# A change to a kernel

A Trainium2 kernel in raw Bass. Each change is traced through the code before it is run; then its result is given, and at the end why.

## The inputs

From the reference program:

~~~python
kernel_name = 'mk_sandwich_d1_jaxref_r8_4c7486'
_drawn_inputs = setup_inputs
def setup_inputs(seed: int=0):
    np.random.seed(seed)
    _w = jnp.asarray
    def _L0_attn_setup():
        import jax, jax.numpy as jnp
        import numpy as np
        Bsz, L, D, N = (2, 256, 128, 16)
        LN_EPS = 1e-05
        key = jax.random.key(seed)
        ks = jax.random.split(key, 5)
        A_log = -jnp.broadcast_to(jnp.log(jnp.arange(1, N + 1, dtype=jnp.float32))[None, :], (D, N))
        return {'x': jax.random.normal(ks[0], (Bsz, L, D), jnp.float32), 'W_dt': jax.random.normal(ks[1], (D, D), jnp.float32) * 0.02, 'b_dt': jnp.zeros((D,), jnp.float32), 'W_B': jax.random.normal(ks[2], (N, D), jnp.float32) * 0.02, 'W_C': jax.random.normal(ks[3], (N, D), jnp.float32) * 0.02, 'D_param': jnp.ones((D,), jnp.float32), 'A_log': A_log, 'gamma': jnp.ones((D,), jnp.float32), 'beta': jnp.zeros((D,), jnp.float32)}
    _L0_attn_in = _L0_attn_setup()
    def _L0_ffn_setup():
        import jax, jax.numpy as jnp
        import numpy as np
        B, S, D, H, E = (2, 256, 128, 512, 8)
        TOP_K = 2
        key = jax.random.key(seed)
        ks = jax.random.split(key, 5)
        scale = 0.02
        return {'x': jax.random.normal(ks[0], (B, S, D), dtype=jnp.float32), 'gate_w': jax.random.normal(ks[1], (D, E), dtype=jnp.float32) * scale, 'gate_b': jnp.zeros((E,), dtype=jnp.float32), 'w1': jax.random.normal(ks[2], (E, D, H), dtype=jnp.float32) * scale, 'b1': jnp.zeros((E, H), dtype=jnp.float32), 'w2': jax.random.normal(ks[3], (E, H, D), dtype=jnp.float32) * scale, 'b2': jnp.zeros((E, D), dtype=jnp.float32)}
    _L0_ffn_in = _L0_ffn_setup()
    _d = {'L0_attn_x': _L0_attn_in['x'], 'L0_attn_W_dt': _L0_attn_in['W_dt'], 'L0_attn_b_dt': _L0_attn_in['b_dt'], 'L0_attn_W_B': _L0_attn_in['W_B'], 'L0_attn_W_C': _L0_attn_in['W_C'], 'L0_attn_D_param': _L0_attn_in['D_param'], 'L0_attn_A_log': _L0_attn_in['A_log'], 'L0_attn_gamma': _L0_attn_in['gamma'], 'L0_attn_beta': _L0_attn_in['beta'], 'L0_ffn_gate_w': _L0_ffn_in['gate_w'], 'L0_ffn_gate_b': _L0_ffn_in['gate_b'], 'L0_ffn_w1': _L0_ffn_in['w1'], 'L0_ffn_b1': _L0_ffn_in['b1'], 'L0_ffn_w2': _L0_ffn_in['w2'], 'L0_ffn_b2': _L0_ffn_in['b2']}
    _x0 = _d['L0_attn_x']
    _d['L0_attn_x'] = jax.random.normal(jax.random.fold_in(jax.random.key(seed), 1), (8, 512, 128), dtype=_x0.dtype)
    del _x0
    return _d
def setup_inputs(seed=0):
    import zlib
    import numpy as np
    out = dict(_drawn_inputs(seed))
    spreads = {'L0_attn_b_dt': (0.0, 0.1),
     'L0_attn_D_param': (1.0, 0.2),
     'L0_attn_gamma': (1.0, 0.2),
     'L0_attn_beta': (0.0, 0.1),
     'L0_ffn_gate_b': (0.0, 0.1),
     'L0_ffn_b1': (0.0, 0.1),
     'L0_ffn_b2': (0.0, 0.1)}
    factors = {}
    for name, (base, spread) in spreads.items():
        noise = np.random.default_rng([zlib.crc32(name.encode()), seed]).standard_normal(out[name].shape)
        drawn = base * np.exp(spread * noise) if base else spread * noise
        out[name] = jnp.asarray(drawn.astype(out[name].dtype))
    for name, factor in factors.items():
        out[name] = (out[name] * factor).astype(out[name].dtype)
    return out
~~~

## The kernel

This version passes the check below. Parts that the changes do not touch are left out, as marked.

~~~python
from contextlib import ExitStack
import concourse.bass as bass
from concourse import mybir
F32 = mybir.dt.float32
F32R = mybir.dt.float32r
BF16 = mybir.dt.bfloat16
I32 = mybir.dt.int32
U32 = mybir.dt.uint32
ALU = mybir.AluOpType
ACT = mybir.ActivationFunctionType
AX = mybir.AxisListType
P = 128
EPS = 1e-5
SEQS, T, D, N = 8, 512, 128, 16
E, HID, TOPK = 8, 512, 2
K = T // P
J = P // N
UNITS = D // J
TILES = K * TOPK + E - 1
SLOTS = TILES * P
HC = HID // P
NX = 5
NO = 3
# ... lines 24 to 30 stand in the diff
PLAN = (
# ... lines 32 to 46 stand in the diff
LAST_LAG = max(at + times - 1 for _, at, times in PLAN) // UNITS
def order():
    return [(kind, half - (at + r) // UNITS, r) for half in (0, 1) for u in range(UNITS)
            for kind, at, times in PLAN for r in range(times) if (at + r) % UNITS == u]
def program(nc, x, w_dt_t, w_bc_t, biases, b1, d_param, a_log, gamma, beta, gate_w, gate_b, w1, w2, out):
# ... lines 52 to 57 stand in the diff
        def sb(name, shape, dt=F32):
            return ctx.enter_context(nc.sbuf_tensor(name, shape, dt))
        def bank(name):
            return ctx.enter_context(nc.psum_tensor(name, [P, 512], F32))
# ... lines 62 to 71 stand in the diff
        iota_e = sb("iota_e", [P, K, E])
        restart = sb("restart", [P, E, K])
        iota_ji = sb("iota_ji", [1, TILES * E], I32)
# ... lines 75 to 82 stand in the diff
        skip = sb("skip", [P, D])
        b1_t = sb("b1_t", [P, E * HC])
        gate = sb("gate", [D, E])
# ... lines 86 to 100 left out
        lv = sb("lv", [P, 2, K])
        rs = sb("rs", [P, 2, 2, K])
        u_t = sb("u_t", [P, 2, K, D])
# ... lines 104 to 119 stand in the diff
        ch = sb("ch", [P, NU, T])
        y = sb("y", [P, K, D])
        st_y = sb("st_y", [P, K, 6])
# ... lines 123 to 129 left out
        x1 = sb("x1", [P, SEQS * K, D])
        x2 = sb("x2", [P, 2, K, D])
        yx_t = sb("yx_t", [D, T])
# ... lines 133 to 168 left out
        yg = sb("yg", [P, TOPK, K, D])
        mix = sb("mix", [P, K, D])
        st_m = sb("st_m", [P, K, 6])
# ... lines 172 to 179 stand in the diff
        out_ps = bank("out_ps")
# ... lines 181 to 189 stand in the diff
            tile_hid hid_ready tile_folded hid_t_ready tile_out tile_copied mix_ready mix_stats mix_mom mix_log
            mix_scale out_ready written""".split()
# ... lines 192 to 198 stand in the diff
        stored = [ctx.enter_context(nc.semaphore(f"stored{i}")) for i in range(NO)]
        steps = order()
        def after(eng, sem, n):
            if not (isinstance(n, int) and n <= 0):
                eng.wait_ge(sem, n)
        def alone(eng, *waits):
            for _, n in waits:
                if not isinstance(n, int):
                    eng.compute_val(n)
            eng.wait_ge(s["dve_set"], 1)
            for sem, n in waits:
                after(eng, sem, n)
# ... lines 211 to 217 left out
        def turns(per, b, i):
            return per // 2 * (b - i)
        def tile_seen(b, j, n):
            return TILES * b + (j - n + 1 if j >= n else 0)
        def walk(eng, parts, begun=()):
            def iteration(it, first, last):
                if "begin" in parts:
                    parts["begin"]()
                for kind, c, r in steps:
                    if kind in parts and 2 * first + c >= 0 and 2 * last + c < SEQS and (
                            kind not in ONCE or 2 * last + c == 0) and not (kind in begun and c == last == 0):
                        parts[kind](2 * it + c, c % 2, r)
            ahead = LAST_LAG // 2
            for it in range(ahead):
                iteration(it, it, it)
            with eng.Fori(ahead, SEQS // 2) as it:
                iteration(it, ahead, SEQS // 2 - 1)
            for it in range(SEQS // 2, SEQS // 2 + ahead):
                iteration(it, it, it)
        block = ctx.enter_context(nc.Block())
        @block.sync
        def _(sp):
            def load(b, i, _):
                if isinstance(b, int) and b < 2:
                    return
                alone(sp, (s["skip_ready"], 2 * b - 3))
                sp.dma_start(xs[:, i], x_in[b]).then_inc(x_loaded[i], 16)
            def reload(b, i, _):
                alone(sp, (s["x1_ready"], b))
                sp.dma_start(xr[:], x_in[b]).then_inc(s["x_reloaded"], 16)
            def weights(b, i, c):
                if c + 2 < E:
                    sp.wait_ge(s["w_split_lo"], c + 1)
                    sp.dma_start(w1_f[:, c % 2], w1[c + 2]).then_inc(w1_loaded[c % 2], 16)
            def fill(b, i, _):
                for e in range(2):
                    sp.dma_start(w1_f[:, e], w1[e]).then_inc(w1_loaded[e], 16)
            def weights_2(b, i, _):
                sp.dma_start(w2_f[:].rearrange("p (e c d) -> p e c d", e=E, c=HC),
                             w2.rearrange("e (c p) d -> p e c d", p=P)).then_inc(s["w_ld"], 16)
                sp.wait_ge(s["zero_set"], 1)
                sp.dma_start(mix[:, 0, 0:E], zeros[:, 0:E]).then_inc(s["written"], 16)
# ... lines 260 to 279 stand in the diff
                else:
                    after(sp, s["tile_turned"], tile_seen(b, j, NX))
                sp.dma_start(xt[:, j % NX], slots_in[i][j * P:(j + 1) * P, :]).then_inc(tile_loaded[j % NX], 16)
            def tile_keep(b, i, j):
                if j == 0:
                    alone(sp, (s["results_free"], b), (s["tile_copied"], TILES * b + j + 1))
                else:
                    sp.wait_ge(s["tile_copied"], TILES * b + j + 1)
                sp.dma_start(slots_out[i][j * P:(j + 1) * P, :], ot[:, j % NO]).then_inc(stored[j % NO], 16)
            def result(b, i, _):
                alone(sp, (s["out_ready"], b + 1))
                sp.dma_start(x_out[b], mix[:]).then_inc(s["written"], 16)
            sp.dma_start(xs[:, 0], x_in[0]).then_inc(x_loaded[0], 16)
            for dst, src in ((bias_f[:], biases.rearrange("(p c) -> p c", p=P)), (w_dt[:], w_dt_t), (w_bc[:], w_bc_t),
                             (decay[:], a_log), (gam[:], gamma[:, None]), (bet[:], beta[:, None]),
                             (skip[:], d_param[None, :].to_broadcast([P, D])), (gate[:], gate_w), (b1_t[:], b1),
                             (gate_bias[:], gate_b[None, :].to_broadcast([P, E]))):
                sp.dma_start(dst, src).then_inc(s["small"], 16)
            sp.dma_start(xs[:, 1], x_in[1]).then_inc(x_loaded[1], 16)
            sp.wait_ge(s["bias_split"], 5)
            for r in range(3):
                sp.dma_start(bias_rows[r].rearrange("(p c) -> p c", p=P), bias_parts[:, r]).then_inc(s["bias_out"], 16)
# ... lines 302 to 308 stand in the diff
        def _(pool):
# ... lines 310 to 319 stand in the diff
                          *((loaded, 16 * TILES // NX * (b - 1)) for loaded in tile_loaded))
                for q in (2 * r, 2 * r + 1):
                    nc.gpsimd.indirect_dma_start(
                        out=slots_in[i], out_offset=bass.IndirectOffsetOnAxis(pos[:, i, q:q + 1], 0),
                        in_=x2[:, i, q % K, :], in_offset=None).then_inc(scattered[i], 16)
            def gather(b, i, r):
                if r == 0:
                    alone(pool, (s["results_free"], b + 1), *((done, 16 * TILES // NO * (b + 1)) for done in stored))
# ... lines 328 to 331 left out
            def skip_path(b, i, _):
                pool.wait_ge(s["skip_ready"], 2 * b + 1)
                nc.gpsimd.tensor_tensor(u_t[:, i], u_t[:, i], skip[:, None, :].to_broadcast([P, K, D]),
# ... lines 335 to 349 stand in the diff
            pool.wait_ge(s["pool_set"], 1)
            nc.gpsimd.affine_select(out=ident[:], in_=ident[:], compare_op=ALU.not_equal, fill=1.0, base=0,
# ... lines 352 to 364 stand in the diff
            def rsqrt(src, logs, dst, log_sem, done, n):
                nc.scalar.activation(logs, src, ACT.Ln, bias=eps[:, 0:1]).then_inc(log_sem, 1)
                act.wait_ge(log_sem, n)
                nc.scalar.activation(dst, logs, ACT.Exp, scale=-0.5).then_inc(done, 1)
            def scales(b, i, _):
                act.wait_ge(s["moments"], b + 1)
                nc.scalar.activation(lv[:, 0], mv[:, i, :, 1], ACT.Ln, bias=eps[:, 0:1])
                nc.scalar.activation(lv[:, 1], mv[:, i, :, 1], ACT.Ln, bias=eps[:, 1:2],
                                     scale=1.0 + EPS).then_inc(s["logs"], 1)
                act.wait_ge(s["logs"], b + 1)
                nc.scalar.activation(rs[:, i], lv[:], ACT.Exp, scale=-0.5).then_inc(s["scales"], 1)
            def channels(b, i, _):
                act.wait_ge(s["turned"], b + 1)
# ... lines 378 to 388 stand in the diff
                act.wait_ge(s["sp_abs"], b + 1)
# ... lines 390 to 406 stand in the diff
                                     ACT.Copy).then_inc(s["w_split_hi"], 1)
            def y_copy(b, i, _):
                act.wait_ge(s["reduced"], UNITS * (b + 1))
                after(act, s["logits_ps"], b)
                nc.scalar.activation(yx_t[:], y_ps[:], ACT.Copy).then_inc(s["y_copied"], 1)
            def y_scale(b, i, _):
                act.wait_ge(s["y_mom"], b + 1)
                rsqrt(mv_y[:, :, 1], lv_y[:], rs_y[:], s["y_log"], s["y_scale"], b + 1)
            def x1_scale(b, i, _):
                act.wait_ge(s["x1_mom"], b + 1)
                rsqrt(mv_1[:, :, 1], lv_1[:], rs_1[:], s["x1_log"], s["x1_scale"], b + 1)
            def gate_copy(b, i, _):
                act.wait_ge(s["x2_turned"], b + 1)
                nc.scalar.activation(yx_t[:], misc[:], ACT.Copy).then_inc(s["x2_copied"], 1)
            def gate_exp(b, i, _):
                act.wait_ge(s["route_max"], b + 1)
                nc.scalar.activation(r_exp[:], r_sub[:], ACT.Exp).then_inc(s["route_exp"], 1)
            def tile_turn(b, i, j):
                act.wait_ge(s["tile_turned"], TILES * b + j + 1)
                after(act, s["tile_hid"], TILES * b + j - 1)
                nc.scalar.activation(xt_hi[:, (i + j) % 2], turn[:, 0:P], ACT.Copy).then_inc(s["tile_hi"], 1)
            def tile_up(b, i, j):
                act.wait_ge(s["tile_hid"], TILES * b + j + 1)
                after(act, s["tile_folded"], TILES * b + j - 1)
                nc.scalar.activation(hid[:, (i + j) % 2], hid_ps[:], ACT.Copy).then_inc(s["hid_ready"], 1)
            picked = {}
            def begin():
# ... lines 434 to 436 left out
            def tile_named(b, i, j):
                if j == 0:
                    alone(act, (s["routed"], b + 1))
                picked[i, j] = pick(i, j)
            def tile_copy(b, i, j):
                e = picked[i, j] if (i, j) in picked else pick(i, j)
                act.wait_ge(s["tile_folded"], TILES * b + j + 1)
                after(act, s["tile_out"], TILES * b + j - 1)
# ... lines 445 to 448 left out
            def tile_keep(b, i, j):
                act.wait_ge(s["tile_out"], TILES * b + j + 1)
                after(act, stored[j % NO], 16 * (TILES // NO * b + j // NO))
                nc.scalar.activation(ot[:, j % NO], out_ps[:, 0:D], ACT.Copy).then_inc(s["tile_copied"], 1)
# ... lines 453 to 456 left out
            act.wait_ge(s["dve_set"], 1)
            scales(0, 0, 0)
            act.wait_ge(s["small"], 16 * 10)
# ... lines 460 to 467 stand in the diff
        @block.vector
        def _(dve):
            def moments(src, st_, mv_, n_tiles, st_sem, mv_sem, n):
# ... lines 471 to 473 left out
                alone(dve, (st_sem, n))
# ... lines 475 to 477 left out
            def stats(b, i, _):
                alone(dve, (x_loaded[i], turns(16, b, i) + 16))
                moments(lambda k: xs[:, i, k, :], st, mv[:, i], K, s["stats"], s["moments"], b + 1)
            def norm(b, i, _):
                dve.wait_ge(s["scales"], b + 1)
                after(dve, s["turned"], b - 1)
                for k in range(K):
                    last = nc.vector.tensor_scalar(xn[:, i, k], xs[:, i, k], mv[:, i, k, 0:1], rs[:, i, 1, k:k + 1],
                                                   ALU.subtract, ALU.mult)
                last.then_inc(s["normed"], 1)
            def skip_path(b, i, _):
                for k in range(K):
                    last = nc.vector.tensor_scalar(u_t[:, i, k], xs[:, i, k], mv[:, i, k, 0:1], rs[:, i, 0, k:k + 1],
                                                   ALU.subtract, ALU.mult)
# ... lines 492 to 511 stand in the diff
                dve.wait_ge(s["driven"], n + 1)
                after(dve, s["weighed"], n - NU + 1)
                nc.vector.tensor_tensor_scan(hs[:, r % NU], ab[:, r % 2], bx[:, r % 2], 0.0, ALU.mult,
                                             ALU.add).then_inc(s["scanned"], 1)
            def weights(b, i, c):
                cols = slice(c * HID, (c + 1) * HID)
                dve.wait_ge(s["w_split_hi"], c + 1)
                nc.vector.tensor_tensor(w_lo[:, cols], w1_f[:, c % 2], w_hi[:, cols].bitcast(F32),
                                        ALU.subtract).then_inc(s["w_split_lo"], 1)
            def y_sum(b, i, _):
                dve.wait_ge(s["y_turned"], b + 1)
                dve.wait_ge(s["skip_ready"], 2 * b + 2)
                nc.vector.tensor_tensor(y[:], turn[:].rearrange("p (k d) -> p k d", k=K), u_t[:, i],
                                        ALU.add).then_inc(s["y_ready"], 1)
                alone(dve, (s["y_ready"], b + 1))
                moments(lambda k: y[:, k, :], st_y, mv_y, K, s["y_stats"], s["y_mom"], b + 1)
            def y_norm(b, i, _):
                dve.wait_ge(s["y_scale"], b + 1)
                for k in range(K):
                    last = nc.vector.tensor_scalar(y[:, k], y[:, k], mv_y[:, k, 0:1], rs_y[:, k:k + 1],
                                                   ALU.subtract, ALU.mult)
# ... lines 533 to 535 left out
                nc.vector.tensor_tensor(x1[:, bass.ds(K * b, K), :], y[:], xr[:], ALU.add).then_inc(s["x1_ready"], 1)
            def x1_stats(b, i, _):
                alone(dve, (s["x1_ready"], b + 1))
                moments(lambda k: x1[:, bass.ds(K * b + k, 1), :], st_1, mv_1, K, s["x1_stats"], s["x1_mom"], b + 1)
            def x1_norm(b, i, _):
                dve.wait_ge(s["x1_scale"], b + 1)
                after(dve, scattered[i], turns(16 * TOPK * K, b, i))
# ... lines 543 to 549 left out
            def gate_max(b, i, _):
                dve.wait_ge(s["logits_ps"], b + 1)
                nc.vector.tensor_tensor(logit[:], misc[:, 0:K * E].rearrange("p (k e) -> p k e", k=K),
                                        gate_bias[:, None, :].to_broadcast([P, K, E]), ALU.add).then_inc(s["logits_ready"], 1)
                dve.wait_ge(s["logits_ready"], b + 1)
                nc.vector.tensor_reduce(r_max[:], logit[:], AX.X, ALU.max).then_inc(s["max_ready"], 1)
                dve.wait_ge(s["max_ready"], b + 1)
                nc.vector.tensor_tensor(r_sub[:], logit[:], by_tile(r_max), ALU.subtract).then_inc(s["route_max"], 1)
# ... lines 558 to 571 left out
            def second(b, i, _):
# ... lines 573 to 577 left out
                nc.vector.tensor_tensor(mask[:], hot[:, 0], hot[:, 1], ALU.add).then_inc(s["mask_ready"], 1)
            def starts(b, i, _):
# ... lines 580 to 592 left out
                nc.vector.tensor_tensor(pos_e[:], misc[:, 0:K * E].rearrange("p (k e) -> p k e", k=K),
                                        pos_b[:].rearrange("p e k -> p k e"), ALU.add).then_inc(s["prefix_used"], 1)
# ... lines 595 to 608 left out
            def tile_turn(b, i, j):
                dve.wait_ge(s["tile_hi"], TILES * b + j + 1)
                nc.vector.tensor_tensor(xt_lo[:, (i + j) % 2], turn[:, 0:P], xt_hi[:, (i + j) % 2].bitcast(F32),
                                        ALU.subtract).then_inc(s["tile_lo"], 1)
            def mix_results(b, i, _):
                dve.wait_ge(gathered[i], turns(16 * TOPK * K, b, i) + 16 * TOPK * K)
                after(dve, s["written"], 16 * (b + 1))
                for k in range(K):
                    last = nc.vector.tensor_scalar(mix[:, k], yg[:, 0, k], weight[:, i, 0, k:k + 1], None, ALU.mult)
                last.then_inc(s["mix_half"], 1)
                dve.wait_ge(s["mix_half"], b + 1)
                for k in range(K):
                    last = nc.vector.scalar_tensor_tensor(out=mix[:, k], in0=yg[:, 1, k], scalar=weight[:, i, 1, k:k + 1],
                                                          in1=mix[:, k], op0=ALU.mult, op1=ALU.add)
                last.then_inc(s["mix_ready"], 1)
            def mix_stats(b, i, _):
                alone(dve, (s["mix_ready"], b + 1))
                moments(lambda k: mix[:, k, :], st_m, mv_m, K, s["mix_stats"], s["mix_mom"], b + 1)
            def result(b, i, _):
                dve.wait_ge(s["mix_scale"], b + 1)
                for k in range(K):
                    last = nc.vector.tensor_scalar(mix[:, k], mix[:, k], mv_m[:, k, 0:1], rs_m[:, k:k + 1],
                                                   ALU.subtract, ALU.mult)
# ... lines 632 to 634 left out
            nc.vector.memset(zeros[:], 0.0).then_inc(s["zero_set"], 1)
# ... lines 636 to 638 left out
            moments(lambda k: xs[:, 0, k, :], st, mv[:, 0], K, s["stats"], s["moments"], 1)
            norm(0, 0, 0)
# ... lines 641 to 643 left out
            nc.vector.tensor_tensor(bias_r[:], bias_f[:], bias_parts[:, 0], ALU.subtract).then_inc(s["bias_split"], 1)
            dve.wait_ge(s["bias_split"], 2)
            nc.vector.tensor_copy(bias_parts[:, 1], bias_r[:]).then_inc(s["bias_split"], 1)
            dve.wait_ge(s["bias_split"], 3)
# ... lines 648 to 660 stand in the diff
                                    ALU.min).then_inc(s["consts"], 1)
            walk(dve, dict(stats=stats, norm=norm, skip=skip_path, dt=dt_gx, rest=rest, drive=drive, scan=scan,
                           weights=weights, y_sum=y_sum, y_norm=y_norm, x1_stats=x1_stats, x1_norm=x1_norm,
                           gate_max=gate_max, softmax=softmax, second=second, starts=starts, slots=slots, tile_turn=tile_turn,
                           mix=mix_results, mix_stats=mix_stats, result=result),
                 begun=("stats", "norm"))
        @block.tensor
# ... lines 668 to 707 stand in the diff
                after(pe, s["tile_lo"], TILES * (b - 1))
                for k in range(K):
                    last = nc.tensor.matmul(turn[:, k * P:(k + 1) * P], yx_t[:, k * P:(k + 1) * P], ident[:], start=True,
                                            stop=True, is_transpose=True)
# ... lines 712 to 718 stand in the diff
                last.then_inc(s["x2_turned"], 1)
            def gate_logits(b, i, _):
                pe.wait_ge(s["x2_copied"], b + 1)
                for k in range(K):
                    last = nc.tensor.matmul(misc[:, k * E:(k + 1) * E], yx_t[:, k * P:(k + 1) * P], gate[:], start=True,
                                            stop=True)
                last.then_inc(s["logits_ps"], 1)
            def count(b, i, _):
                pe.wait_ge(s["mask_ready"], b + 1)
                m = mask[:].rearrange("p k e -> p (k e)")
                nc.tensor.matmul(misc[:, 0:K * E], before[:], m, start=True, stop=True)
                nc.tensor.matmul(misc[:, K * E:2 * K * E], ones[:], m, start=True, stop=True).then_inc(s["prefix_ready"], 1)
            def tile_turn(b, i, j):
                pe.wait_ge(tile_loaded[j % NX], 16 * (TILES // NX * b + j // NX + 1))
                after(pe, s["tile_lo"], TILES * b + j)
                if j == 0:
                    after(pe, s["y_ready"], min(b + 2, SEQS) if isinstance(b, int) else b + 2)
                nc.tensor.matmul(turn[:, 0:P], xt[:, j % NX], ident[:], start=True, stop=True,
                                 is_transpose=True).then_inc(s["tile_turned"], 1)
            picked = {}
            def begin():
# ... lines 740 to 742 left out
            def tile_pick(b, i, j):
                if j == 0:
                    alone(pe, (s["routed"], b + 1), (s["w_split_lo"], E), (s["w_ld"], 16))
                picked[i, j] = pick(i, j)
            def tile_up(b, i, j):
# ... lines 748 to 750 left out
                after(pe, s["hid_ready"], TILES * b + j)
# ... lines 752 to 755 left out
            def tile_fold(b, i, j):
                pe.wait_ge(s["hid_ready"], TILES * b + j + 1)
                after(pe, s["hid_t_ready"], TILES * b + j)
                for c in range(HC):
                    last = nc.tensor.matmul(fold_ps[:, c * P:(c + 1) * P], hid[:, (i + j) % 2, c * P:(c + 1) * P], ident[:],
                                            start=True, stop=True, is_transpose=True)
                last.then_inc(s["tile_folded"], 1)
            def tile_down(b, i, j):
                e = picked[i, j] if (i, j) in picked else pick(i, j)
                pe.wait_ge(s["hid_t_ready"], TILES * b + j + 1)
                after(pe, s["tile_copied"], TILES * b + j)
# ... lines 767 to 769 left out
                    last = nc.tensor.matmul(o, hid_t[:, (i + j) % 2, c * P:(c + 1) * P], w2_f[:, bass.ds(e * HC * D + c * D, D)],
                                            start=False, stop=(c == HC - 1))
                last.then_inc(s["tile_out"], 1)
# ... lines 773 to 781 stand in the diff
def kernel(**inputs):
    import numpy as np
    import concourse.bacc as bacc
    from concourse.bass_utils import run_bass_kernel_spmd
    a = {k: np.asarray(v) for k, v in inputs.items()}
# ... lines 787 to 797 stand in the diff
        "gate_b": a["L0_ffn_gate_b"],
        "w1": a["L0_ffn_w1"],
        "w2": a["L0_ffn_w2"],
    }
    arrays = {k: np.ascontiguousarray(v) for k, v in arrays.items()}
    nc = bacc.Bacc("TRN2", target_bir_lowering=False, num_devices=1)
    args = [nc.dram_tensor(k, v.shape, mybir.dt.from_np(v.dtype), kind="ExternalInput").ap() for k, v in arrays.items()]
    out = nc.dram_tensor("out", (SEQS, T, D), F32, kind="ExternalOutput").ap()
# ... lines 806 to 808 left out
~~~

## The check

Each version is built for the chip and then run in the instruction-level simulator with its race detector on. The run must end, and the outputs must be finite and agree with the reference within bounds. A version can fail by a data race, a semaphore race, a deadlock, NaN or inf, wrong values, a read of memory that it has not written, or a refusal by the build. The simulator fills memory that was never written with NaN and refuses most reads of bytes that still belong to an earlier tile.

## Change 1, to the kernel above

~~~diff
--- before.py
+++ after.py
@@ -24,7 +24,8 @@
 assert TILES % NX == 0 and TILES % NO == 0
 TOP_LINKS, SECOND_LINKS, START_LINKS, SLOT_LINKS = 8, 6, 9, 4
 NU = 4
-FOLD_AT = D - J
+CHUNK = UNITS // K
+NC = K
 NBIAS = E * D + D
 BC = NBIAS // P
 BDT_AT = E * D
@@ -32,15 +33,15 @@
     ("rep", UNITS, UNITS), ("turn", 4, 1), ("count", 45, 1), ("y_copy", 35, 1), ("y_sum", 36, 1),
     ("scan", UNITS + 1, UNITS), ("weigh", UNITS + 1, UNITS), ("scales", 3, 1), ("tile_keep", 56, TILES),
     ("decay", UNITS, UNITS), ("tile_turn", 52, TILES), ("drive", UNITS, UNITS), ("tile_load", 50, TILES),
-    ("y_scale", 37, 1), ("x1_scale", 39, 1), ("channels", 4, 1), ("tile_up", 53, TILES), ("states_copy", 7, 1),
-    ("readout_copy", 8, 1), ("gate_copy", 41, 1), ("tile_fold", 54, TILES), ("tile_copy", 54, TILES),
+    ("y_scale", 37, 1), ("x1_scale", 39, 1), ("channels", 4, 1), ("tile_up", 53, TILES), ("states_copy", 5, 1),
+    ("rows_out", 6, 1), ("spread_rows", 7, UNITS - CHUNK + 1), ("gate_copy", 41, 1), ("tile_fold", 54, TILES), ("tile_copy", 54, TILES),
     ("tile_named", 53, TILES), ("load", 0, 1), ("fill", UNITS, 1), ("weights_2", 28, 1), ("clear", 36, 2),
-    ("weights", UNITS + 4, E), ("stats", 2, 1), ("norm", 3, 1), ("softplus", 5, 1), ("dt", 6, 1),
-    ("split", 6, 1), ("rest", 8, 1), ("stack", 9, 1), ("reload", 33, 1), ("skip", 10, 1), ("y_norm", 37, 1),
+    ("weights", UNITS + 4, E), ("stats", 2, 1), ("norm", 3, 1), ("softplus", 6, 1), ("dt", 7, 1),
+    ("rest", 6, 1), ("reload", 33, 1), ("skip", 10, 1), ("y_norm", 37, 1),
     ("x1_norm", 39, 1), ("gate_max", 41, 1), ("x1_stats", 38, 1), ("gate_exp", 42, 1), ("softmax", 42, 1),
     ("second", 43, 1), ("slots", 46, 1), ("mix", 76, 1), ("mix_stats", 77, 1), ("mix_scale", 78, 1),
     ("result", 79, 1), ("reduce", UNITS + 3, UNITS), ("y_turn", 35, 1), ("starts", 45, 1),
-    ("tile_down", 55, TILES), ("delta", 4, 1), ("states", 7, 1), ("readout", 7, 1), ("gate_turn", 40, 1),
+    ("tile_down", 55, TILES), ("states", 4, 1), ("delta", 6, 1), ("gate_turn", 40, 1),
     ("tile_pick", 52, TILES), ("scatter", 46, 4), ("gather", 70, 4), ("gate_logits", 41, 1),
 )
 ONCE = ("fill", "weights", "weights_2", "clear")
@@ -52,6 +53,7 @@
     slots_in = [nc.dram_tensor(f"slots_in{i}", [SLOTS, D], F32, kind="Internal").ap() for i in range(2)]
     slots_out = [nc.dram_tensor(f"slots_out{i}", [SLOTS, D], F32, kind="Internal").ap() for i in range(2)]
     bias_rows = nc.dram_tensor("bias_rows", [3, NBIAS], BF16, kind="Internal").ap()
+    c_dram = [nc.dram_tensor(f"c_dram{i}", [N, T], F32, kind="Internal").ap() for i in range(2)]
     x_in = x.rearrange("b (k p) d -> b p k d", p=P)
     x_out = out.rearrange("b (k p) d -> b p k d", p=P)
     with ExitStack() as ctx:
@@ -62,10 +64,8 @@
         ident = sb("ident", [P, P])
         ones = sb("ones", [P, P])
         before = sb("before", [P, P])
-        spread_f = sb("spread_f", [P, J, N, J])
-        spread = sb("spread", [P, J, P], F32R)
-        fold_f = sb("fold_f", [P, N, J])
-        fold = sb("fold", [P, FOLD_AT + D])
+        choose_f = sb("choose_f", [64, N])
+        choose = sb("choose", [64, N], F32R)
         ones_b = sb("ones_b", [3, 512], BF16)
         iota_i = sb("iota_i", [P, K * E], I32)
         iota_k = sb("iota_k", [P, E * K], I32)
@@ -75,8 +75,7 @@
         iota_j = sb("iota_j", [1, TILES, E])
         eps = sb("eps", [P, 2])
         w_dt = sb("w_dt", [D, D])
-        w_bc = sb("w_bc", [D, 2 * N])
-        w_rep = sb("w_rep", [D, 2, N, J])
+        w_bc = sb("w_bc", [D, P])
         decay = sb("decay", [P, UNITS])
         gam = sb("gam", [D, 1])
         bet = sb("bet", [D, 1])
@@ -104,16 +103,11 @@
         xn = sb("xn", [P, 2, K, D])
         xa = sb("xa", [D, 2, T])
         sp_l = sb("sp_l", [D, T])
-        dt = sb("dt", [D, T])
-        gx = sb("gx", [D, T])
-        dt_hi = sb("dt_hi", [D, T], F32R)
-        dt_lo = sb("dt_lo", [D, T], F32R)
-        gx_hi = sb("gx_hi", [D, T], F32R)
-        gx_lo = sb("gx_lo", [D, T], F32R)
-        dt_s = sb("dt_s", [P, 2, 2, T], F32R)
-        gx_s = sb("gx_s", [P, 2, 2, T], F32R)
-        b_rep = sb("b_rep", [P, 2, T])
-        c_rep = sb("c_rep", [P, 2, T])
+        dt = sb("dt", [D, 2, T])
+        gx = sb("gx", [D, 2, T])
+        b_rows = sb("b_rows", [64, 2, T], F32R)
+        c_rows = sb("c_rows", [P, 2, T])
+        c_rep = sb("c_rep", [P, NC, CHUNK, T])
         ab = sb("ab", [P, 2, T])
         bx = sb("bx", [P, 2, T])
         hs = sb("hs", [P, NU, T])
@@ -172,8 +166,7 @@
         mv_m = sb("mv_m", [P, K, 2])
         lv_m = sb("lv_m", [P, K])
         rs_m = sb("rs_m", [P, K])
-        dt_ps = bank("dt_ps")
-        gx_ps = bank("gx_ps")
+        b_ps = [bank("b_ps0"), bank("b_ps1")]
         y_ps = bank("y_ps")
         misc = bank("misc")
         turn = bank("turn")
@@ -181,9 +174,9 @@
         hid_ps = bank("hid_ps")
         fold_ps = bank("fold_ps")
         names = """consts results_free pool_set mix_half prefix_used dve_set small bias_split bias_out bias_in w_ld
-            w_split_hi w_split_lo w_rep_set decay_exp decay_set zero_set zeroed stats moments logs scales normed
-            turned xa_ready b_ps b_ready c_ps c_ready z_ps sp_abs sp_exp sp_log dt_ready gx_ready dt_hi_ready
-            gx_hi_ready dt_lo_ready gx_lo_ready dt_rep gx_rep decayed driven scanned weighed reduced skip_ready
+            w_split_hi w_split_lo decay_exp decay_set zero_set zeroed stats moments logs scales normed
+            turned xa_ready rows_ps b_hi_ready b_ready c_ready z_ps sp_abs sp_exp sp_log dt_ready gx_ready
+            b_rep decayed driven scanned weighed reduced skip_ready
             y_ready y_stats y_mom y_copied y_turned y_log y_scale y_normed x1_ready x1_stats x1_mom x1_log x1_scale
             x2_ready x_reloaded x2_turned x2_copied logits_ps logits_ready max_ready top_chain second_chain
             start_chain slot_chain route_max route_exp mask_ready prefix_ready routed tile_turned tile_hi tile_lo
@@ -192,7 +185,8 @@
         s = {n: ctx.enter_context(nc.semaphore(n)) for n in names}
         x_loaded = [ctx.enter_context(nc.semaphore(f"x_loaded{i}")) for i in range(2)]
         tile_loaded = [ctx.enter_context(nc.semaphore(f"tile_loaded{i}")) for i in range(NX)]
-        stacked = [ctx.enter_context(nc.semaphore(f"stacked{i}")) for i in range(2)]
+        c_stored = [ctx.enter_context(nc.semaphore(f"c_stored{i}")) for i in range(2)]
+        c_loaded = [ctx.enter_context(nc.semaphore(f"c_loaded{i}")) for i in range(NC)]
         scattered = [ctx.enter_context(nc.semaphore(f"scattered{i}")) for i in range(2)]
         gathered = [ctx.enter_context(nc.semaphore(f"gathered{i}")) for i in range(2)]
         w1_loaded = [ctx.enter_context(nc.semaphore(f"w1_loaded{i}")) for i in range(2)]
@@ -260,20 +254,20 @@
             def clear(b, i, r):
                 sp.dma_start(slots_in[r].rearrange("(j p) d -> p j d", p=P),
                              zeros[:, None, :].to_broadcast([P, TILES, D])).then_inc(s["zeroed"], 16)
-            def stack(b, i, _):
-                if not isinstance(b, int):
-                    sp.compute_val(b + 1)
-                alone(sp, (s["dt_rep"], UNITS * (b - 1)), (s["gx_rep"], UNITS * (b - 1)))
-                for hi, lo, hi_sem, lo_sem, dst in ((dt_hi, dt_lo, s["dt_hi_ready"], s["dt_lo_ready"], dt_s),
-                                                    (gx_hi, gx_lo, s["gx_hi_ready"], s["gx_lo_ready"], gx_s)):
-                    alone(sp, (hi_sem, b + 1))
-                    for h in range(2):
-                        sp.dma_start(dst[0:64, i, h].bitcast(F32),
-                                     hi[64 * h:64 * h + 64, :].bitcast(F32)).then_inc(stacked[i], 16)
-                    alone(sp, (lo_sem, b + 1))
-                    for h in range(2):
-                        sp.dma_start(dst[64:128, i, h].bitcast(F32),
-                                     lo[64 * h:64 * h + 64, :].bitcast(F32)).then_inc(stacked[i], 16)
+            def rows_out(b, i, _):
+                alone(sp, (s["c_ready"], b + 1))
+                after(sp, c_loaded[NC - 1], 16 * (b - 1))
+                sp.dma_start(c_dram[i], c_rows[64:64 + N, i]).then_inc(c_stored[i], 16)
+            def spread_rows(b, i, r):
+                q = r // CHUNK
+                if r % CHUNK:
+                    return
+                if q == 0:
+                    alone(sp, (c_stored[i], turns(16, b, i) + 16))
+                after(sp, s["weighed"], UNITS * (b - 1) + CHUNK * (q + 1))
+                sp.dma_start(c_rep[:, q].rearrange("p n t -> p (n t)"),
+                             c_dram[i][CHUNK * q:CHUNK * (q + 1), :].rearrange("n t -> (n t)")[None, :]
+                             .to_broadcast([P, CHUNK * T])).then_inc(c_loaded[q], 16)
             def tile_load(b, i, j):
                 if j == 0:
                     alone(sp, (scattered[i], turns(16 * TOPK * K, b, i) + 16 * TOPK * K), (s["tile_turned"], TILES * b))
@@ -302,7 +296,7 @@
             sp.wait_ge(s["bias_out"], 48)
             sp.dma_start(bias[:], bias_rows).then_inc(s["bias_in"], 16)
             walk(sp, dict(load=load, fill=fill, weights_2=weights_2, clear=clear, reload=reload,
-                          weights=weights, stack=stack, tile_load=tile_load,
+                          weights=weights, rows_out=rows_out, spread_rows=spread_rows, tile_load=tile_load,
                           tile_keep=tile_keep, result=result))
             sp.wait_ge(s["written"], 16 * (SEQS + 1))
         @block.gpsimd
@@ -310,10 +304,10 @@
             def weigh(b, i, r):
                 n = UNITS * b + r
                 pool.wait_ge(s["scanned"], n + 1)
-                if r == 0:
-                    pool.wait_ge(s["c_ready"], b + 1)
+                if r % CHUNK == 0:
+                    pool.wait_ge(c_loaded[r // CHUNK], 16 * (b + 1))
                 after(pool, s["reduced"], n - NU + 1)
-                nc.gpsimd.tensor_tensor(ch[:, r % NU], hs[:, r % NU], c_rep[:, i], ALU.mult).then_inc(s["weighed"], 1)
+                nc.gpsimd.tensor_tensor(ch[:, r % NU], hs[:, r % NU], c_rep[:, r // CHUNK, r % CHUNK], ALU.mult).then_inc(s["weighed"], 1)
             def scatter(b, i, r):
                 if r == 0:
                     alone(pool, (s["routed"], b + 1), (s["zeroed"], 16 * 2),
@@ -335,15 +329,14 @@
                                         ALU.mult).then_inc(s["skip_ready"], 1)
             def dt_gx(b, i, _):
                 pool.wait_ge(s["dt_ready"], b + 1)
-                nc.gpsimd.tensor_tensor(gx[:], dt[:], xa[:, i], ALU.mult).then_inc(s["gx_ready"], 1)
+                after(pool, s["driven"], UNITS * (b - 1))
+                nc.gpsimd.tensor_tensor(gx[:, i], dt[:, i], xa[:, i], ALU.mult).then_inc(s["gx_ready"], 1)
             def result(b, i, _):
                 pool.wait_ge(s["results_free"], b + 2)
                 nc.gpsimd.tensor_tensor(mix[:], mix[:], x1[:, bass.ds(K * b, K), :], ALU.add).then_inc(s["out_ready"], 1)
             nc.gpsimd.memset(ident[:], 0.0)
-            nc.gpsimd.memset(spread_f[:], 0.0)
-            nc.gpsimd.memset(fold_f[:], 0.0)
+            nc.gpsimd.memset(choose_f[:], 0.0)
             nc.gpsimd.memset(before[:], 1.0)
-            nc.gpsimd.memset(fold[:], 0.0)
             nc.gpsimd.iota(iota_i[:], pattern=[[0, K], [1, E]], base=0, channel_multiplier=0)
             nc.gpsimd.iota(iota_k[:], pattern=[[0, E], [1, K]], base=0, channel_multiplier=0)
             nc.gpsimd.iota(iota_ji[:], pattern=[[1, TILES], [0, E]], base=0, channel_multiplier=0).then_inc(s["pool_set"], 1)
@@ -352,13 +345,11 @@
                                     pattern=[[-1, P]], channel_multiplier=1)
             nc.gpsimd.affine_select(out=before[:], in_=before[:], compare_op=ALU.is_gt, fill=0.0, base=0,
                                     pattern=[[1, P]], channel_multiplier=-1)
-            nc.gpsimd.affine_select(out=fold_f[:], in_=fold_f[:], compare_op=ALU.not_equal, fill=1.0, base=0,
-                                    pattern=[[-J, N], [-1, J]], channel_multiplier=1)
-            nc.gpsimd.affine_select(out=spread_f[:], in_=spread_f[:], compare_op=ALU.not_equal, fill=1.0, base=0,
-                                    pattern=[[-J, J], [0, N], [-1, J]], channel_multiplier=1).then_inc(s["pool_set"], 1)
+            nc.gpsimd.affine_select(out=choose_f[:], in_=choose_f[:], compare_op=ALU.not_equal, fill=1.0, base=0,
+                                    pattern=[[-1, N]], channel_multiplier=1).then_inc(s["pool_set"], 1)
             pool.wait_ge(s["pool_set"], 2)
-            nc.gpsimd.affine_select(out=spread_f[:], in_=spread_f[:], compare_op=ALU.not_equal, fill=1.0, base=-64,
-                                    pattern=[[-J, J], [0, N], [-1, J]], channel_multiplier=1).then_inc(s["pool_set"], 1)
+            nc.gpsimd.affine_select(out=choose_f[:], in_=choose_f[:], compare_op=ALU.not_equal, fill=1.0, base=-32,
+                                    pattern=[[-1, N]], channel_multiplier=1).then_inc(s["pool_set"], 1)
             walk(pool, dict(weigh=weigh, skip=skip_path, dt=dt_gx, scatter=scatter, gather=gather, result=result))
         @block.scalar
         def _(act):
@@ -378,11 +369,11 @@
                 nc.scalar.activation(xa[:, i], misc[:], ACT.Identity, bias=bet[:, 0:1],
                                      scale=gam[:, 0:1]).then_inc(s["xa_ready"], 1)
             def states_copy(b, i, _):
-                act.wait_ge(s["b_ps"], b + 1)
-                nc.scalar.activation(b_rep[:, i], misc[:], ACT.Copy).then_inc(s["b_ready"], 1)
-            def readout_copy(b, i, _):
-                act.wait_ge(s["c_ps"], b + 1)
-                nc.scalar.activation(c_rep[:, i], misc[:], ACT.Copy).then_inc(s["c_ready"], 1)
+                act.wait_ge(s["rows_ps"], b + 1)
+                after(act, s["b_rep"], UNITS * (b - 1))
+                nc.scalar.activation(b_rows[:, i], misc[0:64, :], ACT.Copy).then_inc(s["b_hi_ready"], 1)
+                after(act, c_stored[i], turns(16, b, i))
+                nc.scalar.activation(c_rows[64:P, i], misc[64:P, :], ACT.Copy).then_inc(s["c_ready"], 1)
             def softplus(b, i, _):
                 act.wait_ge(s["z_ps"], b + 1)
                 nc.scalar.activation(sp_l[:], misc[:], ACT.Abs).then_inc(s["sp_abs"], 1)
@@ -390,17 +381,12 @@
                 nc.scalar.activation(sp_l[:], sp_l[:], ACT.Exp, scale=-1.0).then_inc(s["sp_exp"], 1)
                 act.wait_ge(s["sp_exp"], b + 1)
                 nc.scalar.activation(sp_l[:], sp_l[:], ACT.Ln, bias=ones[:, 0:1]).then_inc(s["sp_log"], 1)
-            def split(b, i, _):
-                act.wait_ge(s["dt_ready"], b + 1)
-                after(act, stacked[1 - i], 64 * (b - 1 + i) if i == 0 else 64 * (b + 1))
-                nc.scalar.activation(dt_hi[:], dt[:], ACT.Copy).then_inc(s["dt_hi_ready"], 1)
-                act.wait_ge(s["gx_ready"], b + 1)
-                nc.scalar.activation(gx_hi[:], gx[:], ACT.Copy).then_inc(s["gx_hi_ready"], 1)
             def decay_(b, i, r):
                 n = UNITS * b + r
-                act.wait_ge(s["dt_rep"], n + 1)
+                if r == 0:
+                    act.wait_ge(s["dt_ready"], b + 1)
                 after(act, s["scanned"], n - 1)
-                nc.scalar.activation(ab[:, r % 2], dt_ps[:], ACT.Exp, scale=decay[:, r:r + 1]).then_inc(s["decayed"], 1)
+                nc.scalar.activation(ab[:, r % 2], dt[:, i], ACT.Exp, scale=decay[:, r:r + 1]).then_inc(s["decayed"], 1)
             def weights(b, i, c):
                 act.wait_ge(w1_loaded[c % 2], 16 * (c // 2 + 1))
                 nc.scalar.activation(w_hi[:, c * HID:(c + 1) * HID], w1_f[:, c % 2],
@@ -460,8 +446,8 @@
             nc.scalar.activation(decay[:], decay[:], ACT.Exp).then_inc(s["decay_exp"], 1)
             act.wait_ge(s["decay_set"], 1)
             walk(act, dict(begin=begin, tile_named=tile_named, scales=scales, channels=channels,
-                           states_copy=states_copy, readout_copy=readout_copy,
-                           softplus=softplus, split=split, decay=decay_, weights=weights, y_copy=y_copy, y_scale=y_scale,
+                           states_copy=states_copy,
+                           softplus=softplus, decay=decay_, weights=weights, y_copy=y_copy, y_scale=y_scale,
                            x1_scale=x1_scale, gate_copy=gate_copy, gate_exp=gate_exp, tile_turn=tile_turn,
                            tile_up=tile_up, tile_copy=tile_copy, tile_keep=tile_keep, mix_scale=mix_scale),
                  begun=("scales",))
@@ -492,20 +478,20 @@
                 last.then_inc(s["skip_ready"], 1)
             def dt_gx(b, i, _):
                 dve.wait_ge(s["sp_log"], b + 1)
-                nc.vector.scalar_tensor_tensor(out=dt[:], in0=misc[:], scalar=0.0, in1=sp_l[:], op0=ALU.max,
+                after(dve, s["decayed"], UNITS * (b - 1))
+                nc.vector.scalar_tensor_tensor(out=dt[:, i], in0=misc[:], scalar=0.0, in1=sp_l[:], op0=ALU.max,
                                                op1=ALU.add).then_inc(s["dt_ready"], 1)
             def rest(b, i, _):
-                dve.wait_ge(s["dt_hi_ready"], b + 1)
-                nc.vector.tensor_tensor(dt_lo[:], dt[:], dt_hi[:].bitcast(F32), ALU.subtract).then_inc(s["dt_lo_ready"], 1)
-                dve.wait_ge(s["gx_hi_ready"], b + 1)
-                nc.vector.tensor_tensor(gx_lo[:], gx[:], gx_hi[:].bitcast(F32), ALU.subtract).then_inc(s["gx_lo_ready"], 1)
+                dve.wait_ge(s["b_hi_ready"], b + 1)
+                nc.vector.tensor_tensor(b_rows[32:64, i], misc[32:64, :], b_rows[32:64, i].bitcast(F32),
+                                        ALU.subtract).then_inc(s["b_ready"], 1)
             def drive(b, i, r):
                 n = UNITS * b + r
                 if r == 0:
-                    dve.wait_ge(s["b_ready"], b + 1)
-                dve.wait_ge(s["gx_rep"], n + 1)
+                    dve.wait_ge(s["gx_ready"], b + 1)
+                dve.wait_ge(s["b_rep"], n + 1)
                 after(dve, s["scanned"], n - 1)
-                nc.vector.tensor_tensor(bx[:, r % 2], gx_ps[:], b_rep[:, i], ALU.mult).then_inc(s["driven"], 1)
+                nc.vector.tensor_tensor(bx[:, r % 2], b_ps[r % 2][:], gx[:, i], ALU.mult).then_inc(s["driven"], 1)
             def scan(b, i, r):
                 n = UNITS * b + r
                 dve.wait_ge(s["decayed"], n + 1)
@@ -648,13 +634,10 @@
             nc.vector.tensor_tensor(bias_s[:], bias_r[:], bias_parts[:, 1], ALU.subtract).then_inc(s["bias_split"], 1)
             dve.wait_ge(s["bias_split"], 4)
             nc.vector.tensor_copy(bias_parts[:, 2], bias_s[:]).then_inc(s["bias_split"], 1)
-            nc.vector.tensor_copy(w_rep[:], w_bc[:].rearrange("d (c n) -> d c n", c=2)[:, :, :, None]
-                                  .to_broadcast([D, 2, N, J])).then_inc(s["w_rep_set"], 1)
             dve.wait_ge(s["decay_exp"], 1)
             nc.vector.tensor_scalar(decay[:], decay[:], -1.0, None, ALU.mult).then_inc(s["decay_set"], 1)
             dve.wait_ge(s["pool_set"], 3)
-            nc.vector.tensor_copy(spread[:], spread_f[:].rearrange("p a n j -> p a (n j)"))
-            nc.vector.tensor_reduce(fold[:, FOLD_AT:FOLD_AT + J], fold_f[:].rearrange("p n j -> p j n"), AX.X, ALU.add)
+            nc.vector.tensor_copy(choose[:], choose_f[:])
             nc.vector.tensor_copy(iota_e[:], iota_i[:].rearrange("p (k e) -> p k e", k=K))
             nc.vector.tensor_copy(iota_j[:], iota_ji[:].rearrange("p (j e) -> p j e", e=E))
             nc.vector.tensor_scalar(restart[:], iota_k[:].rearrange("p (e k) -> p e k", e=E), 1.0, None,
@@ -668,40 +651,33 @@
         def _(pe):
             def turn_x(b, i, _):
                 pe.wait_ge(s["normed"], b + 1)
-                after(pe, s["c_ready"], b)
+                after(pe, s["dt_ready"], b)
                 after(pe, s["prefix_used"], b - 2)
                 for k in range(K):
                     last = nc.tensor.matmul(misc[:, k * P:(k + 1) * P], xn[:, i, k], ident[:], start=True, stop=True,
                                             is_transpose=True)
                 last.then_inc(s["turned"], 1)
             def states(b, i, _):
-                pe.wait_ge(s["dt_ready"], b + 1)
-                nc.tensor.matmul(misc[:], w_rep[:, 0].rearrange("d n j -> d (n j)"), xa[:, i], start=True,
-                                 stop=True).then_inc(s["b_ps"], 1)
-            def readout(b, i, _):
+                pe.wait_ge(s["xa_ready"], b + 1)
+                nc.tensor.matmul(misc[:], w_bc[:], xa[:, i], start=True, stop=True).then_inc(s["rows_ps"], 1)
+            def delta(b, i, _):
                 pe.wait_ge(s["b_ready"], b + 1)
-                nc.tensor.matmul(misc[:], w_rep[:, 1].rearrange("d n j -> d (n j)"), xa[:, i], start=True,
-                                 stop=True).then_inc(s["c_ps"], 1)
-            def delta(b, i, _):
-                pe.wait_ge(s["xa_ready"], b + 1)
+                pe.wait_ge(s["c_ready"], b + 1)
                 nc.tensor.matmul(misc[:], w_dt[:], xa[:, i], start=True, stop=False)
                 pe.wait_ge(s["bias_in"], 16)
                 nc.tensor.matmul(misc[:], bias[:, BDT_AT:BDT_AT + D], ones_b[:], start=False, stop=True).then_inc(s["z_ps"], 1)
             def rep(b, i, r):
                 n = UNITS * b + r
                 if r == 0:
-                    pe.wait_ge(stacked[i], turns(128, b, i) + 128)
-                h, m = divmod(r, J)
-                after(pe, s["decayed"], n)
-                nc.tensor.matmul(dt_ps[:], spread[:, m], dt_s[:, i, h], start=True, stop=True).then_inc(s["dt_rep"], 1)
-                after(pe, s["driven"], n)
-                nc.tensor.matmul(gx_ps[:], spread[:, m], gx_s[:, i, h], start=True, stop=True).then_inc(s["gx_rep"], 1)
+                    pe.wait_ge(s["b_ready"], b + 1)
+                after(pe, s["driven"], n - 1)
+                nc.tensor.matmul(b_ps[r % 2][:], choose[:, r:r + 1].to_broadcast([64, P]), b_rows[:, i], start=True, stop=True).then_inc(s["b_rep"], 1)
             def reduce(b, i, r):
                 n = UNITS * b + r
                 pe.wait_ge(s["weighed"], n + 1)
                 if r == 0:
                     after(pe, s["y_copied"], b)
-                nc.tensor.matmul(y_ps[:], fold[:, FOLD_AT - J * r:FOLD_AT - J * r + D], ch[:, r % NU], start=(r == 0),
+                nc.tensor.matmul(y_ps[:], ident[:], ch[:, r % NU], start=(r == 0),
                                  stop=(r == UNITS - 1)).then_inc(s["reduced"], 1)
             def y_turn(b, i, _):
                 pe.wait_ge(s["y_copied"], b + 1)
@@ -712,7 +688,7 @@
                 last.then_inc(s["y_turned"], 1)
             def gate_turn(b, i, _):
                 pe.wait_ge(s["x2_ready"], b + 1)
-                pe.wait_ge(s["c_ready"], min(b + 3, SEQS) if isinstance(b, int) else b + 3)
+                pe.wait_ge(s["dt_ready"], min(b + 3, SEQS) if isinstance(b, int) else b + 3)
                 for k in range(K):
                     last = nc.tensor.matmul(misc[:, k * P:(k + 1) * P], x2[:, i, k], ident[:], start=True, stop=True,
                                             is_transpose=True)
@@ -773,9 +749,8 @@
             pe.wait_ge(s["pool_set"], 2)
             turn_x(0, 0, 0)
             pe.wait_ge(s["pool_set"], 3)
-            pe.wait_ge(s["w_rep_set"], 1)
             pe.wait_ge(s["consts"], 1)
-            walk(pe, dict(begin=begin, tile_pick=tile_pick, turn=turn_x, states=states, readout=readout, delta=delta, rep=rep, reduce=reduce, y_turn=y_turn,
+            walk(pe, dict(begin=begin, tile_pick=tile_pick, turn=turn_x, states=states, delta=delta, rep=rep, reduce=reduce, y_turn=y_turn,
                           gate_turn=gate_turn, gate_logits=gate_logits, count=count, tile_turn=tile_turn,
                           tile_up=tile_up, tile_fold=tile_fold, tile_down=tile_down),
                  begun=("turn",))
@@ -787,11 +762,11 @@
     arrays = {
         "x": a["L0_attn_x"],
         "w_dt_t": a["L0_attn_W_dt"].T,
-        "w_bc_t": np.concatenate([a["L0_attn_W_B"], a["L0_attn_W_C"]]).T,
+        "w_bc_t": np.concatenate([a["L0_attn_W_B"]] * 4 + [a["L0_attn_W_C"]] * 4).T,
         "biases": np.concatenate([a["L0_ffn_b2"].ravel(), a["L0_attn_b_dt"]]),
         "b1": a["L0_ffn_b1"].reshape(E * HC, P).T,
         "d_param": a["L0_attn_D_param"],
-        "a_log": a["L0_attn_A_log"].reshape(UNITS, J, N).transpose(2, 1, 0).reshape(P, UNITS),
+        "a_log": a["L0_attn_A_log"],
         "gamma": a["L0_attn_gamma"],
         "beta": a["L0_attn_beta"],
         "gate_w": a["L0_ffn_gate_w"],
~~~

### Trace

1. Hunks in order.
- Constants and `PLAN`: `CHUNK`, `NC`; `FOLD_AT` goes; `rows_out`, `spread_rows` enter; `split`, `stack`, `readout`, `readout_copy` leave; `states` 4, `states_copy` 5, `rest`, `delta` and `softplus` 6, `dt` 7.
- `c_dram[2]` in DRAM; `choose_f`, `choose` replace `spread`, `fold`; `w_bc` becomes [D,128]; `w_rep` goes.
- `dt`, `gx` gain two slots; `b_rows`, `c_rows`, `c_rep` [P,4,4,512] replace the split and stacked tiles.
- Banks `dt_ps`, `gx_ps` become `b_ps[0..1]`; semaphores `rows_ps`, `b_hi_ready`, `b_rep`, `c_stored`, `c_loaded` come in.
- SP: `rows_out`, `spread_rows`. Pool: `weigh`, `dt_gx`, constants. ACT: `states_copy`, `decay_`. DVE: `dt_gx`, `rest`, `drive`. PE: `states`, `delta`, `rep`, `reduce`, waits on `misc`.
- Host: `w_bc_t` repeats B and C four times each; `a_log` is passed unpermuted.

2. Arithmetic. J=8, UNITS=16, CHUNK=4. A partition is now a channel d and a unit r a state n. `a_log` is (128,16), so `decay[:, r:r+1]` is the rate of state r per channel. `w_bc[:]` gives `misc` rows 0-63 as four copies of B, rows 64-127 as four of C. `b_rows[:, i]` takes rows 0-63 rounded; `rest` makes rows 32-63 the remainder. `choose` is 1 at p==n and, with `base=-32`, at p==32+n. Column r broadcast over 128 columns therefore yields B_hi[r]+B_lo[r] on every partition. Rows 16-31 and 48-63 meet zeros and are written and finite. `drive` multiplies by `gx`, the scan uses exp(dt·A), `weigh` multiplies by C[r], and `reduce` with `ident` sums 16 units into `y_ps` as [d,t]. The layout matches what `y_turn` expected from the fold.

3. Operand legality. Both operands of `rep` are F32R, written as F32R by ACT and DVE. The stationary operand has element step 0 along the free dimension; the Trainium skill gives no rule that refuses it, and the partition step is one row. This stays a small build risk. `rest` reads one PSUM input and one SBUF input, both starting at partition 32, in place at equal positions. Pool touches no PSUM.

4. `misc` occupancy. `turn` (PE) then `channels` → `xa_ready` → `states` → `rows_ps` → ACT reads 0:64, then 64:128; DVE reads 32:64 after `b_hi_ready`. Can the ACT read of 64:128 overlap the DVE read of 32:64 in one bank? Yes. The Trainium skill's PSUM page says collisions are per bank and 32-partition quadrant, and that different quadrants of one bank run clean. ACT is in quadrants 2 and 3, DVE in 1; the first ACT read, which includes quadrant 1, has finished before `b_hi_ready` counts. `delta` waits for both `b_ready` and `c_ready`. After it, Abs and then DVE `dt_gx` read `misc`; `dt_ready` is the last reader, and `turn_x` waits `dt_ready` b, `gate_turn` waits b+3. With times 16b+at, `gate_turn(b)` is at 16b+40 and `dt(b+2)` at 16b+39, so the wait is met by earlier work. For the last batches `min(..., SEQS)` caps it at 8.

5. Removed waits. ACT `split` waited on `gx_ready`, which ordered Pool's read of `xa[:, i]` before `channels` two batches later. Is that lost? `channels(b)` waits `turned`, whose PE transpose waits `normed` b+1. DVE `norm(b)` at 16b+3 follows `drive(b-2,0)` at 16b-16, which waits `gx_ready` b-1. The order survives through DVE. PE's own reads of `xa` precede `turn_x(b)`. The same `drive` line also orders Pool's read of `dt[:, i]` before DVE rewrites it.

6. Slots of `dt`, `gx`, `b_rows`. For b=2, `dt_gx` waits `decayed` 16 (all of batch 0), Pool waits `driven` 16, ACT waits `b_rep` 16 before rewriting `b_rows[:, 0]`. Batches 0 and 1 skip on n<=0. `sp_l`: `softplus(b)` follows `delta(b)`, after `turn_x(b)`, which has `dt_ready` b. `rep` at n waits `driven` n-1, so unit n-2 has left bank r%2; 16 is even, so parity carries over batches. These close.

7. The C path. `c_rows[64:, i]` at b=2 waits `c_stored[0]` 16; b=3 gives `turns(16,3,1)`=16. `rows_out(b)` stores 16 rows after `c_ready`. It waits only on `c_loaded[3]` 16(b-1). DMAs do not finish in issue order, so could chunks 0-2 of batch b-2 still read `c_dram[i]`? `spread_rows(b-1, q=3)` is at 16(b-1)+19=16b+3, before `rows_out(b)` at 16b+6 on SP, and it waits `weighed` 16(b-2)+16. Every `weigh` chunk of b-2 waited its own `c_loaded[q]` at 16(b-1). So all four reads have landed, and each semaphore has one DMA in flight.

8. `spread_rows`: r runs 0..12, loads at 0,4,8,12, times 16b+7, 11, 15, 19. For b=1, q=0 it waits `weighed` 4; q=3 waits 16. That covers exactly units 4q..4q+3 of batch b-1 in `c_rep[:, q]`. `weigh(b,0)` at 16b+17 and `weigh(b,12)` at 16b+29 wait `c_loaded` 16(b+1), with the loads issued at +7 and +19. The store is seen by `c_stored[i]` at q=0 and later loads follow on SP.

9. Cycles. `spread_rows(1,0)` at 23 needs `weigh(0,3)` at 20; `spread_rows(b,3)` at 16b+19 needs `weigh(b-1,15)` at 16b+16. SP's early `weights` loads need DVE pieces of the same slot, which need no later SP work. In slot 6, `rep` stands before `delta` in `PLAN`, so DVE's `drive` is fed before `rest` is needed; `rest` needs only ACT slot 5. `decay` needs `scan(n-2)`, one slot earlier. No wait points forward.

10. Start-up. `choose_f` gets its last write with `pool_set` 3; DVE waits 3, copies `choose`, then counts `consts`, which PE awaits. `ident` is done by `pool_set` 2. `w_bc` lands under `small` 160, which ACT awaits before any `xa_ready`. Dropping `w_rep_set` loses nothing, as `consts` follows it on DVE.

11. Space. Removed bytes per partition: 4096+4096+512+992+1024+8192+16384=35296. Added: 384+4096+128+32768=37376, with `b_rows` and `c_rows` replacing the old `b_rep` and `c_rep`. Net growth is 2080; the whole sum cannot be formed from the printed lines. PSUM stays at the same number of banks.

12. Forecast: a pass. The riskiest new access is the rewrite of `c_dram[i]`, closed by `after(sp, s["weighed"], UNITS * (b - 1) + CHUNK * (q + 1))` in the preceding `spread_rows`. Remaining doubt lies in the step-0 stationary operand and the same-bank reads in different quadrants.

Verdict before the run: it passes the check (chance of passing: 82 in 100).

### Result

The version passed the check. It also gave the right result on a Trainium2 chip.

## Why change 1 passed

A near version deadlocked:

~~~text
DeadlockException: Deadlock detected!
simulate(): machine quiescent with 6 timeline(s) still parked — deadlock:
  Core 0: DVE waits for ACT, ACT waits for PE, PE waits for SP, SP waits for PL, PL waits for DVE.
  The program has branches, so an instruction said to be still to come may never run.
  Core 0: DVE is stuck at I-7294 (TensorTensor, kernel.py:594): tile_hi (Sem171) is 10 and must be >= 11. ACT I-2218 (Activation, kernel.py:410) would add 1, but comes 1 instruction after I-2217, where ACT is stuck; 79 more instructions would add to it.
[cut]
~~~

From that version to this one:

~~~diff
--- before.py
+++ after.py
@@ -35,5 +35,5 @@
     ("decay", UNITS, UNITS), ("tile_turn", 52, TILES), ("drive", UNITS, UNITS), ("tile_load", 50, TILES),
     ("y_scale", 37, 1), ("x1_scale", 39, 1), ("channels", 4, 1), ("tile_up", 53, TILES), ("states_copy", 5, 1),
-    ("rows_out", 6, 1), ("spread_rows", 8, K), ("gate_copy", 41, 1), ("tile_fold", 54, TILES), ("tile_copy", 54, TILES),
+    ("rows_out", 6, 1), ("spread_rows", 7, UNITS - CHUNK + 1), ("gate_copy", 41, 1), ("tile_fold", 54, TILES), ("tile_copy", 54, TILES),
     ("tile_named", 53, TILES), ("load", 0, 1), ("fill", UNITS, 1), ("weights_2", 28, 1), ("clear", 36, 2),
     ("weights", UNITS + 4, E), ("stats", 2, 1), ("norm", 3, 1), ("softplus", 6, 1), ("dt", 7, 1),
@@ -259,5 +259,8 @@
                 after(sp, c_loaded[NC - 1], 16 * (b - 1))
                 sp.dma_start(c_dram[i], c_rows[64:64 + N, i]).then_inc(c_stored[i], 16)
-            def spread_rows(b, i, q):
+            def spread_rows(b, i, r):
+                q = r // CHUNK
+                if r % CHUNK:
+                    return
                 if q == 0:
                     alone(sp, (c_stored[i], turns(16, b, i) + 16))
~~~

The easiest place to break was SP, whose in-order queue carries both the C spreads and the tile loads. Each spread waits on `after(sp, s["weighed"], UNITS * (b - 1) + CHUNK * (q + 1))`, so it must not sit so far ahead of the `weigh` it needs that this `weigh` depends on SP work queued behind the spread.

The passing entry `("spread_rows", 7, UNITS - CHUNK + 1)` with `if r % CHUNK: return` puts chunk q at 16b+7+4q. Its last needed unit, 4q+3 of batch b-1, is weighed at 16b+4+4q, three slots earlier.

The near version's `("spread_rows", 8, K)` put chunk q at 16b+8+q. Chunk 3 stood at 16b+11 and needed unit 15, weighed at 16b+16. For b=3, SP stops at slot 59 wanting `weighed` 48, reached at slot 64. `tile_load` comes earlier in the plan, so the loads through slot 59 are tiles 0 to 9 of batch 0. Tile 10, loaded at slot 60 and turned at 62, stays behind SP.

The message fits: `tile_hi` is 10 and must be 11, with DVE, ACT, PE, SP and Pool waiting in a ring. It does not name SP's instruction, so b=3, chunk 3 is likely, though the count matches exactly. The rule comes from the code: queues run in order, and no wait may need later work behind itself.

The trace in hindsight. Step 9 decided it: "`spread_rows(b,3)` at 16b+19 needs `weigh(b-1,15)` at 16b+16" is right, and it is the very pair that the near version turned round. Step 8's times 16b+7, 11, 15 and 19 also recount correctly, as do step 7's counts and step 11's 35296, 37376 and 2080 bytes.

Step 12 named the rewrite of `c_dram[i]` as the riskiest access. That ordering is sound, but the risk that the near run shows is the placement of the same wait.

Step 9's "No wait points forward" covers left-out lines as well. The result settles the doubt of step 3 (the build takes the step-0 stationary operand) and of step 4: the different-quadrant reads of `misc` gave right values on the chip.

To carry over. When a wait for a buffer to be free is added to an in-order queue that also carries other stages, compute the slot of the wait and the slot of the last work that it needs, for every chunk including the last; the needed work must not depend on anything queued behind the wait.
